# A change to a kernel

A Trainium2 kernel in raw Bass. Each change is traced through the code before it is run; then its result is given, and at the end why.

## The inputs

The reference program's inputs, by name, type and shape:

~~~text
L0_attn_inputs: float32 [1, 2048, 1024]
L0_attn_conv_w: float32 [3, 1024, 768]
L0_attn_conv_b: float32 [768]
L0_attn_wq: float32 [256, 16, 64]
L0_attn_bq: float32 [16, 64]
L0_attn_wk: float32 [256, 16, 64]
L0_attn_bk: float32 [16, 64]
L0_attn_wv: float32 [256, 16, 64]
L0_attn_bv: float32 [16, 64]
L0_attn_wo: float32 [16, 64, 256]
L0_attn_bo: float32 [256]
L0_attn_proj_w: float32 [256, 1024]
L0_attn_proj_b: float32 [1024]
L0_ffn_weight: float32 [1024, 1024]
L0_ffn_bias: float32 [1024]
L0_ffn_gate_w: float32 [8, 1024]
L0_ffn_in_channel_scale: float32 [8, 1024]
L0_ffn_out_channel_scale: float32 [8, 1024]
~~~

## The kernel

This version passes the check below. Parts that the changes do not touch are left out, as marked.

~~~python
from collections import namedtuple
from contextlib import ExitStack
import concourse.bass as bass
from concourse import mybir
F32 = mybir.dt.float32
F32R = mybir.dt.float32r
ALU = mybir.AluOpType
ACT = mybir.ActivationFunctionType
AX = mybir.AxisListType
P = 128
T = 2048
D = 1024
KD = D // P
# ... lines 14 to 18 left out
TAPS = 3
# ... lines 20 to 25 left out
SCALE = 0.125
HALF = 512
FTOK = 256
FT = FTOK // P
NG = T // FTOK
# ... lines 31 to 34 left out
def group_loop(eng, body):
    for g in range(NG):
        body(g, g % 2)
# ... lines 38 to 41 left out
def late(g):
    return isinstance(g, int) and g == NG - 1
def exists(g):
    return not isinstance(g, int) or 0 <= g < NG
SET_UP = ("first_loaded", "gate_loaded", "bias_loaded", "scales_loaded", "rows_zeroed", "adder_scales", "bias_halved", "w_signed",
          "w_loaded0", "w_loaded1", "w_loaded2", "w_loaded3")
Phase = namedtuple("Phase", "sync pool vector scalar tensor")
# ... lines 49 to 55 stand in the diff
    tag = f"f{turn + 1}"
    def sem(name):
        return sems.enter_context(nc.semaphore(f"{tag}_{name}"))
    first_loaded, gate_loaded, bias_loaded, scales_loaded, rows_zeroed, adder_scales, bias_halved, w_signed, *w_loaded = set_up
# ... lines 60 to 66 left out
    s_full, scaled, hi_done, lo_done = sem("s_full"), sem("scaled"), sem("hi_done"), sem("lo_done")
    o_full, o_copied = sem("o_full"), sem("o_copied")
    m_full, m_scaled = sem("m_full"), sem("m_scaled")
    res_loaded = [sem(f"res_loaded{t}") for t in range(FT)]
    res_biased, y_done = sem("res_biased"), sem("y_done")
    y_stored = [sem(f"y_stored{p}") for p in range(2)]
    if X is not None:
        n_stats, n_mean, n_var, n_rstd, y_normed = (sem(n) for n in ("n_stats", "n_mean", "n_var", "n_rstd", "y_normed"))
        n_full, n_copied, n_differenced = sem("n_full"), sem("n_copied"), sem("n_differenced")
    srcv = src.rearrange("(g t p) d -> g p t d", p=P, t=FT)
# ... lines 77 to 90 stand in the diff
    logT = sb("logT", [P, FTOK])
    four_to_one = sb("four_to_one", [P, E])
    rt4 = sb("rt4", [P, FT, P])
    rT = sb("rT", [P, 2, FTOK], F32R)
    r_max = sb("r_max", [P, FT])
    r_exp = sb("r_exp", [P, FT, E])
# ... lines 97 to 115 left out
    Xp = None if X is None else X[:].rearrange("p k (s m) -> p k s m", s=4)
    p_t, p_n, p_r, p_o, p_s, p_m = banks
# ... lines 118 to 127 left out
    def sync(sp):
        def load_x(g, p):
            if isinstance(g, int) and g in (2, 3):
                sp.wait_ge(t_full, 4 * g - 4)
            sp.dma_start(xin[:, p], srcv[g]).then_inc(x_loaded[p], 16)
        def load_tiles():
            sp.dma_start(xin[:, 0, 0, :], srcv[0][:, 0, :]).then_inc(first_loaded, 16)
            sp.dma_start(xin[:, 0, 1, :], srcv[0][:, 1, :]).then_inc(x_loaded[0], 16)
        def load_gate():
            sp.wait_ge(rows_zeroed, 1 + 2 * turn)
            sp.dma_start(gateT[:, 0:KD * E].rearrange("p (k e) -> p k e", e=E),
                         gate_t.rearrange("(k p) e -> p k e", p=P)).then_inc(gate_loaded, 16)
        def load_scales():
            sp.wait_ge(rows_zeroed, 2 + 2 * turn)
            for q in range(4):
                for rows, scales in zip(scale_rows, (ics, ocs)):
                    sp.dma_start(rows[32 * q:32 * q + E, :], scales).then_inc(scales_loaded, 16)
        def load_w(s):
            sp.dma_start(w_raw[:, 2 * s:2 * s + 2, :], wv[s]).then_inc(w_loaded[s], 16)
        def load_bias():
            sp.dma_start(hbias[:], bias.partition_broadcast(P)).then_inc(bias_loaded, 16)
        def load_res(g, t):
            if first_round(g):
                sp.wait_ge(adder_scales, 7 + 7 * turn)
            sp.dma_start(res[:, t, :], srcv[g][:, t, :]).then_inc(res_loaded[t], 16)
        def store(g, p):
            sp.wait_ge(y_done, 4 * g + 4)
            sp.dma_start(dstv[g], y[:, p]).then_inc(y_stored[p], 16)
# ... lines 156 to 168 left out
        def stored():
            for count in y_stored:
                sp.wait_ge(count, 16 * (NG // 2) + 1)
        return SyncSteps(load_x, load_tiles, load_gate, load_scales, load_w, load_bias, load_res, store, stored, body)
    def pool(pool):
        def zero_gate():
            pool.memset(gateT[:], 0.0).then_inc(rows_zeroed, 1)
        def zero_scales():
            pool.memset(scale_rows[0], 0.0)
            pool.memset(scale_rows[1], 0.0).then_inc(rows_zeroed, 1)
        def set_half():
            pool.memset(minus_half[:], -0.5).then_inc(consts, 1)
        def zero_routing():
            pool.memset(rt4[:], 0.0).then_inc(consts, 1)
            if X is not None:
                pool.memset(Xp[:, :, :, 0:1], 0.0).then_inc(consts, 1)
                pool.memset(Xp[:, :, :, ROW - 1:ROW], 0.0).then_inc(consts, 1)
        def halve_bias():
            pool.wait_ge(bias_loaded, 16 + 16 * turn)
            pool.tensor_scalar(hbias[:], hbias[:], 0.5, None, ALU.mult).then_inc(bias_halved, 1)
        def power(g):
            if first_round(g):
                pool.wait_ge(consts, 1)
            wait(pool, x_normed, g)
            pool.wait_ge(ln_var, g + 1)
            pool.tensor_tensor(rstd[:], vpe[:], minus_half[:], ALU.pow).then_inc(ln_rstd, 1)
        def body(g, p):
# ... lines 196 to 202 left out
            for q in range(4):
                t, h = q // 2, slice(q % 2 * HALF, q % 2 * HALF + HALF)
                pool.wait_ge(res_loaded[t], 16 * g + 16)
                pool.tensor_tensor(res[:, t, h], res[:, t, h], hbias[:, h], ALU.add).then_inc(res_biased, 1)
# ... lines 207 to 219 stand in the diff
            started = y_stored + ([n_full, n_copied, n_rstd, y_normed] if X is not None else [])
            for n, count in enumerate(started):
                dve.memset(start_cells[:, n:n + 1], 0.0).then_inc(count, 1)
        def constants():
            dve.tensor_reduce(four_to_one[:], ident[:].rearrange("p (q r) -> p r q", q=4)[:, 0:E, :], AX.X, ALU.add).then_inc(adder_scales, 1)
            for q in range(4):
                dve.memset(minus_low[32 * q:32 * q + 32, :], -1.0 if q % 2 else 0.0).then_inc(adder_scales, 1)
# ... lines 227 to 248 left out
        def stats(g, p):
            for t in range(FT):
                tile_stats(g, p, t)
            mean_var(g)
# ... lines 253 to 257 left out
        def normalise(g, p):
            for t in range(FT):
                normalise_tile(g, p, t)
        def round_scales():
# ... lines 262 to 267 left out
        def part_scales():
            dve.wait_ge(adder_scales, 6 + 7 * turn)
            for rows, high, out in zip(scale_rows, rounded, (ics3, ocs3)):
                last = dve.scalar_tensor_tensor(out[:], high[:].bitcast(F32), minus_low[:, 0:1], rows, ALU.mult, ALU.add)
            last.then_inc(adder_scales, 1)
        def softmax(g):
# ... lines 274 to 295 left out
        def scale(g, p, k):
            bank = scale_bank(g, k)
            dve.wait_ge(s_full, 8 * g + k + 1)
            dve.tensor_tensor(bank[:, FTOK:HALF], xT[p][:, k, :], bank[:, 0:FTOK], ALU.mult).then_inc(scaled, 1)
        def low(g, p, k):
            dve.wait_ge(hi_done, 8 * g + k + 1)
            wait(dve, m_full, 4 * g - 4)
            dve.tensor_tensor(a_lo[p][:, k, :], scale_bank(g, k)[:, FTOK:HALF], a_hi[p][:, k, :].bitcast(F32),
                              ALU.subtract).then_inc(lo_done, 1)
# ... lines 305 to 326 left out
        def last_stats(t):
# ... lines 328 to 336 left out
            dve.wait_ge(n_mean, NG + t)
            dve.wait_ge(n_rstd, NG + t)
            dve.tensor_scalar(nvpe[:, t:t + 1], nmv[:, t, 1:2], EPS, None, ALU.add).then_inc(n_var, 1)
        def last_normalise(t):
            dve.wait_ge(n_rstd, NG + t + 1)
            dve.tensor_scalar(res[:, t, :], y[:, (NG - 1) % 2, t, :], nmv[:, t, 0:1], nrstd[:, t:t + 1],
                              ALU.subtract, ALU.mult).then_inc(y_normed, 1)
        def difference(g, c):
            dve.wait_ge(n_copied, 4 * g + c + 2)
            dve.tensor_tensor(plane_part(g, c, slice(2, 4)), normed_planes(g, c)[:, :, 2:4, :], plane_part(g, c, slice(0, 2)),
                              ALU.subtract).then_inc(n_differenced, 1)
        def body(g, p):
            for q in range(4):
                if q == 0 and X is not None and exists(g - 1):
                    out_stats(g - 1, 1 - p)
                if exists(g + 1):
                    scale(g + 1, 1 - p, 2 * q)
                    if q:
# ... lines 355 to 361 stand in the diff
                if q == 0 and exists(g + 3):
                    normalise(g + 3, 1 - p)
                if q == 1 and exists(g + 2):
                    softmax(g + 2)
                if q == 2 and X is not None and exists(g - 1):
                    out_normalise(g - 1, 1 - p)
                if q == 3 and exists(g + 1):
                    low(g + 1, 1 - p, KD - 1)
                if q == 3:
                    for t in range(FT):
                        if exists(g + 4):
# ... lines 373 to 387 stand in the diff
                    if X is not None:
                        wait(dve, n_full, 4 * g - 3)
                    else:
                        wait(dve, y_stored[p], 8 * (g - p) + 1)
                dve.tensor_tensor(y[:, p, q // 2, q % 2 * HALF:q % 2 * HALF + HALF], p_m[:, q % 2, :],
# ... lines 393 to 399 stand in the diff
            wait(act, scaled, 8 * g - 16 + 2 * q + 2)
            bank = p_n if early(g) and q % 2 else p_t
            act.copy(xT[p][:, 2 * q:2 * q + 2, :], bank[:].rearrange("p (k t) -> p k t", k=2)).then_inc(t_copied, 1)
        def copy_logits(g):
            act.wait_ge(l_full, g + 1)
            act.copy(logT[:], p_r[:, 0:FTOK]).then_inc(l_copied, 1)
        def exponent(g):
            act.wait_ge(sm_step, 6 * g + 2)
            act.activation(r_exp[:], r_exp[:], ACT.Exp).then_inc(sm_exp, 1)
        def copy_routing(g, p):
            act.wait_ge(r_full, g + 1)
            act.copy(rT[:, p, :], p_r[:, 0:FTOK]).then_inc(r_copied, 1)
        def high(g, p, k):
            act.wait_ge(scaled, 8 * g + k + 1)
            wait(act, m_full, 4 * g - 4)
            act.copy(a_hi[p][:, k, :], scale_bank(g, k)[:, FTOK:HALF]).then_inc(hi_done, 1)
        def sign_w(k):
            act.wait_ge(w_loaded[k // 2], 16 + 16 * turn)
            act.activation(wsign[:, k, :], w_raw[:, k, :], ACT.Sign).then_inc(w_signed, 1)
        def copy_normed(g, c):
            act.wait_ge(n_full, 4 * g + c + 2)
            act.copy(plane_part(g, c, slice(0, 2)), normed_planes(g, c)[:, :, 0:2, :]).then_inc(n_copied, 1)
# ... lines 422 to 451 left out
    def tensor(pe):
# ... lines 453 to 465 left out
        def logits(g, p):
# ... lines 467 to 474 left out
        def logits_back(g):
# ... lines 476 to 481 left out
        def routing(g):
            pe.wait_ge(routing_ready, g + 1)
            for t in range(FT):
                last = pe.transpose(p_r[:, t * P:t * P + P], rt4[:, t, :], ident[:])
            last.then_inc(r_full, 1)
        def in_scale(g, p, k):
# ... lines 488 to 514 left out
        def normed(g, p, c):
# ... lines 516 to 527 left out
        def body(g, p):
            for q in range(4):
# ... lines 530 to 551 left out
                else:
# ... lines 553 to 558 left out
                    if q == 0 and exists(g + 2):
                        logits_back(g + 2)
                    if not first:
                        product(g, p, q, 4, KD)
                if q and exists(g + 3):
# ... lines 564 to 570 stand in the diff
                return nc.alloc_sbuf_tensor_at("f1_w_raw", shape, dt, offset=conv.at)
# ... lines 572 to 683 stand in the diff
STAGES = 3
RING = 3
# ... lines 686 to 691 stand in the diff
    def __init__(self, nc, sems, at, conv_w):
        def sem(name):
            return sems.enter_context(nc.semaphore(f"c_{name}"))
        def sb(name, shape, dt=F32, offset=None):
# ... lines 696 to 698 left out
            if offset is None:
                offset = self.end
                self.end += -(-size // 32) * 32
            return nc.alloc_sbuf_tensor_at(f"c_{name}", shape, dt, offset=offset)
        self.at = self.end = at
# ... lines 704 to 720 stand in the diff
        small = self.end
        self.bqs, self.bks, self.bvs, self.bos = (sb(n, [P, w], F32, small + 32 * i)
                                                  for i, (n, w) in enumerate((("bqs", KH), ("bks", KH), ("bvs", KH), ("bos", WC))))
        self.attention_biases = sem("attention_biases")
    def first_split_high(self, act, c):
        act.wait_ge(self.chunk_used, 16 * (UNITS_C - 1) + c // KQ * 8 + c % KQ + 1)
# ... lines 727 to 730 left out
    def first_split_low(self, dve, c):
        high, low = (x[:, c, :].rearrange("p (t s m) -> p t s m", t=GT, s=4) for x in self.xs)
        tokens = by_tile(self.Y[:, c, :, 0:GTOK // 4])
        dve.wait_ge(self.xs_hi, c + 1)
# ... lines 735 to 740 stand in the diff
            sp.wait_ge(self.filter_ready, 2 * (n - 2) + 2)
        elif n >= 2 * NCH + 2:
            sp.wait_ge(self.sum_made, 2 * (n - 2 - 2 * NCH) + 2)
        taps = slice(0, TAPS, 1 if j < 2 else 2)
        sp.dma_start(self.raw[:, h, taps, :], self.conv_w[c, h, :, taps, :]).then_inc(self.raw_loaded[h], 16)
    def outer_scale(self, act, n):
        h = n % 2
        act.wait_ge(self.raw_loaded[h], 16 * (n // 2) + 16)
        act.mul(self.raw[:, h, 2, :], self.raw[:, h, 2, :], 4.0).then_inc(self.outer_scaled, 1)
    def outer_sum(self, pool, n):
# ... lines 751 to 754 left out
            pool.wait_ge(self.raw_loaded[h], 16 * (n // 2) + 16)
        pool.tensor_tensor(self.raw[:, h, 0, :], self.raw[:, h, 0, :], self.raw[:, h, 2, :], ALU.add).then_inc(self.outer_made, 1)
# ... lines 757 to 772 stand in the diff
    w_loaded, w_hi, w_lo = [sem(f"w_loaded{m}") for m in range(len(attention_weights))], sem("w_hi"), sem("w_lo")
    raw_loaded, outer_made, sum_made = conv.raw_loaded, conv.outer_made, conv.sum_made
    filter_high, filter_ready, chunk_used = conv.filter_high, conv.filter_ready, conv.chunk_used
# ... lines 776 to 782 stand in the diff
        Xp = X[:].rearrange("p k (s m) -> p k s m", s=4)
        def plane(k, s, first=1):
            return Xp[:, k, s, first:first + QUADS4]
        def refill(r):
            return 4 * (r // 8) + r % 4, r // 4 % 2
        @block.sync
        def _(sp):
# ... lines 790 to 796 stand in the diff
                    sp.wait_ge(y_final, c + 1)
                    sp.wait_ge(first_taken, 2 * NCH + c + 1)
                    sp.wait_ge(y_added, 5 * c + 5)
# ... lines 800 to 806 stand in the diff
                sp.wait_ge(first_taken, 2 * NCH + c + 1)
                sp.wait_ge(y_added, 5 * c + 5)
                sp.dma_start(Yd[c], Y[:, c].rearrange("p s m -> p (s m)")).then_inc(y_stored, 16)
        @block.gpsimd
        def _(pool):
            def shift(k):
                wait(pool, plane_step, 7 * k - 5)
                pool.tensor_tensor(room[:, 0], plane(k, 3, 0), plane(k, 1, 0), ALU.add).then_inc(shifted, 1)
                wait(pool, plane_step, 7 * k - 3)
                pool.tensor_tensor(room[:, 1], plane(k, 0, 2), plane(k, 0), ALU.subtract).then_inc(shifted, 1)
            for k in range(KD):
                conv.outer_sum(pool, k + 2)
                shift(k)
            for n in range(KD + 2, 2 * NCH):
                conv.outer_sum(pool, n)
            for n in range(2 * NCH, 4 * NCH):
                conv.outer_sum(pool, n)
        @block.scalar
        def _(act):
            def high(n, f):
                i, h = 2 * n + f, n % 2
                if n < 4 * NCH:
                    act.wait_ge(sum_made, i - 4 * NCH + 1)
                    source = p_u[:, 2 * h + f, :]
# ... lines 831 to 837 stand in the diff
                act.copy(vh[:, 0, k, :], plane(k, 0)).then_inc(data_hi, 1)
                act.copy(vh[:, 1, k, :], plane(k, 3)).then_inc(data_hi, 1)
            def third_high(r):
                k, f = refill(r)
                act.wait_ge(chunk_used, 16 * (2 * NCH - 1) + r + 1)
                act.copy(vh[:, f, k, :], plane(k, 1 + f)).then_inc(data_hi, 1)
            def take_second(n):
                act.wait_ge(chunk_used, 16 * n + 16)
                wait(act, first_taken, n)
                act.mul(room[:, 2], p_m[:, n % 2, 1, :], 1.0 / 24).then_inc(second_taken, 1)
# ... lines 848 to 900 left out
            for n in range(4 * NCH + 2, PAIRS):
                for f in range(2):
                    high(n, f)
                if n % 2 and n >= 4 * NCH + 5:
                    m = (n - 4 * NCH - 5) // 2
                    act.wait_ge(w_loaded[m], 16)
# ... lines 907 to 919 stand in the diff
                dve.scalar_tensor_tensor(p_u[:, 1, :], room[:, 0], 4.0, w, ALU.mult, ALU.add).then_inc(plane_step, 1)
                dve.scalar_tensor_tensor(p0, p0, -3.0, r, ALU.mult, ALU.add).then_inc(plane_step, 1)
                dve.scalar_tensor_tensor(r, r, -5.0, room[:, 1], ALU.mult, ALU.add).then_inc(plane_step, 1)
                dve.wait_ge(plane_step, done + 2)
                dve.scalar_tensor_tensor(p1, p1, -4.0, p_u[:, 1, :], ALU.mult, ALU.add).then_inc(plane_step, 1)
                dve.wait_ge(plane_step, done + 3)
                dve.tensor_tensor(w, p_u[:, 0, :], p0, ALU.subtract).then_inc(plane_step, 1)
                dve.tensor_tensor(p0, p_u[:, 0, :], p0, ALU.add).then_inc(plane_step, 1)
            def sums(n):
                h = n % 2
                dve.wait_ge(outer_made, n + 1)
                if n < 2 * NCH + 2:
                    dve.wait_ge(plane_step, 7 * KD)
                else:
                    dve.wait_ge(filter_ready, 2 * n - 2)
                dve.tensor_tensor(p_u[:, 2 * h, :], raw[:, h, 0, :], raw[:, h, 1, :], ALU.add).then_inc(sum_made, 1)
                dve.tensor_tensor(p_u[:, 2 * h + 1, :], raw[:, h, 0, :], raw[:, h, 1, :], ALU.subtract).then_inc(sum_made, 1)
            def finish(n, f):
# ... lines 938 to 954 left out
            def add(n):
                j, c = n // NCH, n % NCH
                first, second = p_m[:, n % 2, 0, :], p_m[:, n % 2, 1, :]
                if j == 0:
                    dve.wait_ge(second_taken, n + 1)
                    dve.scalar_tensor_tensor(Y[:, c, 0], first, 1.0 / 24, room[:, 2], ALU.mult, ALU.add)
                    dve.scalar_tensor_tensor(Y[:, c, 3], first, 1.0 / 24, room[:, 2], ALU.mult, ALU.subtract).then_inc(first_taken, 1)
                if j == 1:
                    dve.wait_ge(second_taken, n + 1)
                    dve.scalar_tensor_tensor(second, first, -1.0 / 6, room[:, 1], ALU.mult, ALU.subtract).then_inc(y_added, 1)
                    dve.scalar_tensor_tensor(first, first, -1.0 / 6, room[:, 0], ALU.mult, ALU.add).then_inc(y_added, 1)
                    dve.wait_ge(y_scaled, c + 1)
                    dve.wait_ge(y_added, 5 * c + 1)
                    dve.tensor_tensor(Y[:, c, 1], second, Y[:, c, 1], ALU.add).then_inc(y_added, 1)
                    dve.tensor_tensor(Y[:, c, 3], second, Y[:, c, 3], ALU.add).then_inc(y_added, 1)
                    dve.wait_ge(y_added, 5 * c + 2)
                    dve.tensor_tensor(Y[:, c, 0], first, Y[:, c, 0], ALU.add).then_inc(y_added, 1)
                    dve.tensor_tensor(Y[:, c, 2], first, Y[:, c, 2], ALU.add).then_inc(first_taken, 1)
                if j == 2:
                    dve.wait_ge(chunk_used, 16 * n + 16)
# ... lines 975 to 983 stand in the diff
                    add((n - 3) // 2)
                finish(n, 1)
                if n - 2 < KD:
# ... lines 987 to 1011 left out
            for n in range(4 * NCH, PAIRS):
# ... lines 1013 to 1022 left out
                if n % 2 and n >= 4 * NCH + 5:
                    m = (n - 4 * NCH - 5) // 2
                    dve.wait_ge(w_hi, m + 1)
                    whole, high, low = w_parts[m]
# ... lines 1027 to 1032 left out
        def _(pe):
# ... lines 1034 to 1044 left out
            def product(n, h, f, q):
                j, c = n // NCH, n % NCH
                i, k = 4 * n + 2 * h + f, KQ * h + q
                slot, cols = i % RING, slice(q * P, q * P + P)
                start, stop = h == 0 and q == 0, h == 1 and q == KQ - 1
# ... lines 1050 to 1059 stand in the diff
                    last = pe.matmul(out, ring[:, slot, 1, cols], vh[:, f, k, :], start=False, stop=stop)
                last.then_inc(chunk_used, 1)
# ... lines 1062 to 1073 left out
GT = 4
GTOK = GT * P
AG = T // GTOK
# ... lines 1077 to 1089 left out
    after = [("wo", 0, m) for m in range(WC)]
    if not last:
        for n, part in enumerate((0, 2, 1, 3)):
            rounds[14 + n].append(("qk", 1, part))
        after = [("v", 1, n) for n in range(2 * GT)] + after
# ... lines 1095 to 1100 left out
    rounds, after = general(first, last)
# ... lines 1102 to 1106 left out
SECOND_FROM_CONV = dict(xT0=0, ics_hi=12288, rt4=16384, ocs_hi=20480, rT=24576, logT=26624, xT1=32768, ocs3=61440, ocs_raw=61440, a_hi0=65536, ics3=73728, ics_raw=73728,
                        a_lo0=77824, res=112640, oscale=120832, hbias=124928, a_hi1=129024, a_lo1=137216)
SECOND_SMALL = 94368
def attention_phase(nc, block, sems, conv, Yd, x1, x2, x_room, x_at, wp, bp, ident, second_phase):
    def sem(name):
        return sems.enter_context(nc.semaphore(f"a_{name}"))
# ... lines 1113 to 1127 left out
    with ExitStack() as ctx:
        def sb(name, shape, offset, dt=F32):
            return nc.alloc_sbuf_tensor_at(f"a_{name}", shape, dt, offset=conv.at + offset)
        def ps(name, shape):
            return ctx.enter_context(nc.psum_tensor(f"a_{name}", shape, F32))
# ... lines 1133 to 1149 left out
        wp_raw = sb("wp_raw", [P, WC, D], 96256)
        lo["wp"] = sb("wp_lo", [P, WC, D], 96256, F32R)
        hi["wp"] = sb("wp_hi", [P, WC, D], 104448, F32R)
        oT = [sb("oT_hi", [P, KH, GTOK], 112640, F32R), sb("oT_lo", [P, KH, GTOK], 129024, F32R)]
# ... lines 1154 to 1160 stand in the diff
        def second_sb(name, shape, dt=F32):
            if name in SECOND_AT:
# ... lines 1163 to 1188 left out
        def _(sp):
# ... lines 1190 to 1193 left out
            def load_x(g, t):
                n, room, before = place(g, t)
                if n < 2:
                    sp.wait_ge(x_stored[n], 64 * before + 1)
                for s, rows in enumerate(plane_rows):
                    sp.dma_start(room[rows, :], x1v[g, t, s]).then_inc(x_loaded[n], 16)
            def store_x(g, t):
                n, room, before = place(g, t)
# ... lines 1202 to 1255 left out
            for t in range(GT):
                n, _, before = place(AG - 1, t)
# ... lines 1258 to 1625 left out
def macaron_kernel(nc, x, conv_w, conv_b, wq, bq, wk, bk, wv, bv, wo, bo, wp, bp, w_t, bias, gate_t, ics, ocs, out):
    x1 = nc.dram_tensor("x_after_ffn1", (T, D), F32).ap()
    x2 = nc.dram_tensor("x_after_attention", (T, D), F32).ap()
    conv_out = nc.dram_tensor("conv_out", (NCH, P, T), F32).ap()
    with ExitStack() as sems, ExitStack() as ctx:
        ident = ctx.enter_context(nc.sbuf_tensor("ident", [P, P], F32))
        zeroed = sems.enter_context(nc.semaphore("zeroed"))
        set_up = [sems.enter_context(nc.semaphore(f"f_{name}")) for name in SET_UP]
        with nc.Block() as block:
            @block.gpsimd
            def _(pool):
                pool.memset(ident[:], 0.0).then_inc(zeroed, 1)
                pool.wait_ge(zeroed, 1)
                pool.affine_select(out=ident[:], in_=ident[:], compare_op=ALU.not_equal, fill=1.0, base=0,
                                   pattern=[[-1, P]], channel_multiplier=1)
        x_at = nc.sbuf_base
# ... lines 1642 to 1652 stand in the diff
    import concourse.bacc as _bacc
    from concourse import mybir as _mybir
# ... lines 1655 to 1674 left out
    for name, value in laid.items():
        value = _np.ascontiguousarray(value)
        arrays[f"in_{name}_dram"] = value
        args.append(nc.dram_tensor(f"in_{name}_dram", value.shape, _mybir.dt.from_np(value.dtype), kind="ExternalInput").ap())
    args.append(nc.dram_tensor("out_0_dram", (T, D), _mybir.dt.float32, kind="ExternalOutput").ap())
# ... lines 1680 to 1682 left out
~~~

## The check

Each version is built for the chip and then run in the instruction-level simulator with its race detector on. The run must end, and the outputs must be finite and agree with the reference within bounds. A version can fail by a data race, a semaphore race, a deadlock, NaN or inf, wrong values, a read of memory that it has not written, or a refusal by the build. The simulator fills memory that was never written with NaN and refuses most reads of bytes that still belong to an earlier tile.

## Change 1, to the kernel above

~~~diff
--- before.py
+++ after.py
@@ -49,7 +49,7 @@
 SyncSteps = namedtuple("SyncSteps", "load_x load_tiles load_gate load_scales load_w load_bias load_res store stored body")
 PoolSteps = namedtuple("PoolSteps", "zero_gate zero_scales set_half zero_routing power halve_bias body")
 VectorSteps = namedtuple("VectorSteps", "start constants tile_stats mean_var stats normalise_tile normalise round_scales part_scales "
-                                        "softmax scale low last_stats last_normalise difference body")
+                                        "softmax scale low last_stats last_normalise difference n_differenced body")
 ScalarSteps = namedtuple("ScalarSteps", "copy_t sign_w copy_logits exponent copy_routing high copy_normed body")
 TensorSteps = namedtuple("TensorSteps", "transposes logits logits_back routing in_scale normed body")
 def feed_forward(nc, sems, set_up, turn, src, dst, w_t, bias, gate_t, ics, ocs, ident, X, conv, sb, banks):
@@ -77,14 +77,16 @@
     dstv = dst.rearrange("(g t p) d -> g p t d", p=P, t=FT)
     wv = w_t.rearrange("(s k p) o -> s p k o", k=2, p=P)
     wsign, w_raw = sb("wsign", [P, KD, D], F32R), sb("w_raw", [P, KD, D])
-    a_hi = [sb(f"a_hi{p}", [P, KD, FTOK], F32R) for p in range(2)]
-    a_lo = [sb(f"a_lo{p}", [P, KD, FTOK], F32R) for p in range(2)]
+    a_hi = [sb("a_hi0", [P, KD, FTOK], F32R)]
+    a_lo = [sb("a_lo0", [P, KD, FTOK], F32R)]
     xT = [sb(f"xT{p}", [P, KD, FTOK]) for p in range(2)]
     xin = sb("xin", [P, 2, FT, D])
+    ics3 = sb("ics3", [P, D], F32R)
+    a_hi.append(sb("a_hi1", [P, KD, FTOK], F32R))
+    a_lo.append(sb("a_lo1", [P, KD, FTOK], F32R))
     y = sb("y", [P, 2, FT, D])
     res = sb("res", [P, FT, D])
     oscale = sb("oscale", [P, 2, HALF])
-    ics3 = sb("ics3", [P, D], F32R)
     ocs3 = sb("ocs3", [P, D], F32R)
     hbias = sb("hbias", [P, D])
     gateT = sb("gateT", [P, (KD - 1) * E + QROWS])
@@ -207,13 +209,14 @@
                 pool.wait_ge(res_biased, 4 * g + q + 1)
                 pool.wait_ge(m_scaled, 4 * g + q + 1)
                 pool.tensor_tensor(y[:, p, t, h], y[:, p, t, h], res[:, t, h], ALU.add).then_inc(y_done, 1)
-                if q == 0 and X is not None and late(g):
+                if q == 1 and X is not None and late(g):
                     conv.outer_sum(pool, 0)
-                    conv.outer_sum(pool, 1)
                 if q >= 2 and X is not None and late(g):
                     t = q - 2
                     pool.wait_ge(n_var, NG + t)
                     pool.tensor_tensor(nrstd[:, t:t + 1], nvpe[:, t:t + 1], minus_half[:, t:t + 1], ALU.pow).then_inc(n_rstd, 1)
+                if q == 2 and X is not None and late(g):
+                    conv.outer_sum(pool, 1)
         return PoolSteps(zero_gate, zero_scales, set_half, zero_routing, power, halve_bias, body)
     def vector(dve):
         def start():
@@ -355,7 +358,11 @@
                         low(g + 1, 1 - p, 2 * q - 1)
                 if q == 3 and X is not None and exists(g - 1):
                     difference(g - 1, 0)
+                    if late(g):
+                        conv.first_filter(dve, 0, 0)
                     difference(g - 1, 1)
+                    if late(g):
+                        conv.first_filter(dve, 0, 1)
                 if exists(g + 1):
                     scale(g + 1, 1 - p, 2 * q + 1)
                     low(g + 1, 1 - p, 2 * q)
@@ -373,15 +380,13 @@
                             tile_stats(g + 4, p, t)
                         if X is not None and exists(g - 1):
                             difference(g - 1, 2 + t)
+                        if X is not None and late(g):
+                            (last_stats, last_normalise)[t](0)
                     if exists(g + 4):
                         mean_var(g + 4)
-                if q == 2 and X is not None and late(g):
-                    dve.wait_ge(scaled, 8 * NG)
-                    for i in range(RING):
-                        conv.first_filter(dve, i // 2, i % 2)
-                if q == 3 and X is not None and late(g):
-                    last_stats(0)
-                    last_normalise(0)
+                if q == 1 and X is not None and late(g):
+                    dve.wait_ge(n_differenced, 4 * (NG - 2))
+                    conv.early_data(dve, Xp, 0)
                 dve.wait_ge(m_full, 4 * g + q + 1)
                 dve.wait_ge(o_copied, 4 * g + q + 1)
                 if q == 0:
@@ -393,7 +398,7 @@
                                   oscale[:, q % 2, :], ALU.mult).then_inc(m_scaled, 1)
         return VectorSteps(start, constants, tile_stats, mean_var, stats, normalise_tile, normalise, round_scales, part_scales,
                            softmax, scale, low, None if X is None else last_stats, None if X is None else last_normalise,
-                           None if X is None else difference, body)
+                           None if X is None else difference, None if X is None else n_differenced, body)
     def scalar(act):
         def copy_t(g, p, q):
             act.wait_ge(t_full, 4 * g + q + 1)
@@ -564,7 +569,7 @@
                     transposes(g + 3, 1 - p, (0, 1, 3)[q - 1])
         return TensorSteps(transposes, logits, logits_back, routing, in_scale, normed, body)
     return Phase(sync, pool, vector, scalar, tensor)
-def first_phase(nc, sems, set_up, x, x1, w_t, bias, gate_t, ics, ocs, ident, X, conv):
+def first_phase(nc, block, sems, set_up, x, x1, w_t, bias, gate_t, ics, ocs, ident, X, conv, conv_banks):
     with ExitStack() as ctx:
         def sb(name, shape, dt=F32):
             if name == "w_raw":
@@ -572,112 +577,127 @@
             return ctx.enter_context(nc.sbuf_tensor(f"f1_{name}", shape, dt))
         def ps(name, shape):
             return ctx.enter_context(nc.psum_tensor(f"f1_{name}", shape, F32))
-        banks = tuple(ps(name, [P, HALF]) for name in ("p_t", "p_n", "p_r", "p_o")) + (ps("p_s", [P, 2, HALF]), ps("p_m", [P, 2, HALF]))
+        p_s = conv_banks[:, 0]
+        banks = (ps("p_t", [P, HALF]), ps("p_n", [P, HALF]), conv_banks[:, 1, 0, :], conv_banks[:, 1, 1, :], p_s, ps("p_m", [P, 2, HALF]))
+        Xp = X[:].rearrange("p k (s m) -> p k s m", s=4)
         first = feed_forward(nc, sems, set_up, 0, x, x1, w_t, bias, gate_t, ics, ocs, ident, X, conv, sb, banks)
-        with nc.Block() as block:
-            @block.sync
-            def _(sp):
-                f = first.sync(sp)
-                f.load_tiles()
-                f.load_x(1, 1)
-                f.load_gate()
-                f.load_scales()
-                f.load_w(0)
-                f.load_w(1)
-                f.load_bias()
-                f.load_x(2, 0)
-                f.load_w(2)
-                f.load_w(3)
-                for t in range(FT):
-                    f.load_res(0, t)
-                f.load_x(3, 1)
-                group_loop(sp, f.body)
-                f.store(NG - 1, (NG - 1) % 2)
-                f.stored()
-            @block.gpsimd
-            def _(pool):
-                f = first.pool(pool)
-                f.zero_gate()
-                f.zero_scales()
-                f.set_half()
-                f.zero_routing()
-                f.power(0)
-                f.power(1)
-                f.halve_bias()
-                f.power(2)
-                group_loop(pool, f.body)
-            @block.vector
-            def _(dve):
-                f = first.vector(dve)
-                f.start()
-                f.constants()
-                for g in (0, 1):
-                    f.stats(g, g)
-                    f.normalise(g, g)
-                f.round_scales()
-                f.part_scales()
-                f.softmax(0)
-                f.stats(2, 0)
-                for k in range(KD):
-                    f.scale(0, 0, k)
-                    if k:
-                        f.low(0, 0, k - 1)
-                f.low(0, 0, KD - 1)
-                f.normalise(2, 0)
-                f.softmax(1)
-                f.stats(3, 1)
-                group_loop(dve, f.body)
-                for c in range(2):
-                    f.difference(NG - 1, c)
-                f.last_stats(1)
-                f.last_normalise(1)
-                for c in range(2, 4):
-                    f.difference(NG - 1, c)
-            @block.scalar
-            def _(act):
-                f = first.scalar(act)
-                for q in range(4):
-                    f.copy_t(0, 0, q)
-                f.sign_w(0)
-                f.sign_w(1)
-                f.copy_logits(0)
-                for q in range(4):
-                    f.copy_t(1, 1, q)
-                f.sign_w(2)
-                f.exponent(0)
-                f.sign_w(3)
-                f.copy_routing(0, 0)
-                for k in range(KD):
-                    f.high(0, 0, k)
-                f.copy_logits(1)
-                for k in range(4, KD):
-                    f.sign_w(k)
-                f.exponent(1)
-                for q in range(4):
-                    f.copy_t(2, 0, q)
-                group_loop(act, f.body)
-                for c in range(4):
-                    f.copy_normed(NG - 1, c)
-            @block.tensor
-            def _(pe):
-                f = first.tensor(pe)
-                for q in range(4):
-                    f.transposes(0, 0, q)
-                f.logits(0, 0)
-                for q in range(4):
-                    f.transposes(1, 1, q)
-                    if q == 0:
-                        f.logits_back(0)
-                f.routing(0)
-                for k in range(2):
-                    f.in_scale(0, 0, k)
-                f.logits(1, 1)
-                for k in range(2, KD):
-                    f.in_scale(0, 0, k)
-                f.logits_back(1)
-                group_loop(pe, f.body)
-                for c in range(4):
-                    f.normed(NG - 1, (NG - 1) % 2, c)
+        @block.sync
+        def _(sp):
+            f = first.sync(sp)
+            f.load_tiles()
+            f.load_x(1, 1)
+            f.load_gate()
+            f.load_scales()
+            f.load_w(0)
+            f.load_w(1)
+            f.load_bias()
+            f.load_x(2, 0)
+            f.load_w(2)
+            f.load_w(3)
+            for t in range(FT):
+                f.load_res(0, t)
+            f.load_x(3, 1)
+            group_loop(sp, f.body)
+            conv.load(sp, 2)
+            f.store(NG - 1, (NG - 1) % 2)
+            conv.load(sp, 3)
+        @block.gpsimd
+        def _(pool):
+            f = first.pool(pool)
+            f.zero_gate()
+            f.zero_scales()
+            f.set_half()
+            f.zero_routing()
+            f.power(0)
+            f.power(1)
+            f.halve_bias()
+            f.power(2)
+            group_loop(pool, f.body)
+        @block.vector
+        def _(dve):
+            f = first.vector(dve)
+            f.start()
+            f.constants()
+            for g in (0, 1):
+                f.stats(g, g)
+                f.normalise(g, g)
+            f.round_scales()
+            f.part_scales()
+            f.softmax(0)
+            f.stats(2, 0)
+            for k in range(KD):
+                f.scale(0, 0, k)
+                if k:
+                    f.low(0, 0, k - 1)
+            f.low(0, 0, KD - 1)
+            f.normalise(2, 0)
+            f.softmax(1)
+            f.stats(3, 1)
+            group_loop(dve, f.body)
+            conv.early_data(dve, Xp, 1)
+            f.last_stats(1)
+            for c in range(2):
+                f.difference(NG - 1, c)
+            f.last_normalise(1)
+            for i in range(2):
+                conv.first_filter(dve, 1, i)
+            conv.early_data(dve, Xp, 2)
+            for c in range(2, 4):
+                f.difference(NG - 1, c)
+            conv.early_data(dve, Xp, 3)
+            dve.wait_ge(f.n_differenced, 4 * NG)
+            for half in range(2):
+                conv.late_data(dve, Xp, half)
+        @block.scalar
+        def _(act):
+            f = first.scalar(act)
+            for q in range(4):
+                f.copy_t(0, 0, q)
+            f.sign_w(0)
+            f.sign_w(1)
+            f.copy_logits(0)
+            for q in range(4):
+                f.copy_t(1, 1, q)
+            f.sign_w(2)
+            f.exponent(0)
+            f.sign_w(3)
+            f.copy_routing(0, 0)
+            for k in range(KD):
+                f.high(0, 0, k)
+            f.copy_logits(1)
+            for k in range(4, KD):
+                f.sign_w(k)
+            f.exponent(1)
+            for q in range(4):
+                f.copy_t(2, 0, q)
+            group_loop(act, f.body)
+            for c in range(4):
+                f.copy_normed(NG - 1, c)
+        @block.tensor
+        def _(pe):
+            f = first.tensor(pe)
+            for q in range(4):
+                f.transposes(0, 0, q)
+            f.logits(0, 0)
+            for q in range(4):
+                f.transposes(1, 1, q)
+                if q == 0:
+                    f.logits_back(0)
+            f.routing(0)
+            for k in range(2):
+                f.in_scale(0, 0, k)
+            f.logits(1, 1)
+            for k in range(2, KD):
+                f.in_scale(0, 0, k)
+            f.logits_back(1)
+            group_loop(pe, f.body)
+            for k in range(KD):
+                for n in range(2):
+                    conv.early_product(pe, p_s[:, n, 0:EARLY], k, n)
+                if k in (1, 3):
+                    f.normed(NG - 1, (NG - 1) % 2, k - 1)
+                    f.normed(NG - 1, (NG - 1) % 2, k)
+    return first
 QUADS4 = T // 4
 ROW = QUADS4 + 2
 KQ = KD // 2
@@ -686,6 +706,7 @@
 PAIRS = STAGES * NCH * 2
 ENTRIES = 2 * PAIRS
 UNITS_C = STAGES * NCH
+EARLY = (NG - 2) * (FTOK // 4)
 def by_tile(planes):
     return planes.rearrange("p s (t m) -> p t s m", t=GT)
 class Convolution:
@@ -704,17 +725,17 @@
         self.vh = sb("vh", [P, 2, KD, QUADS4], F32R)
         self.vf = sb("vf", [P, 2, KD, QUADS4], F32, self.end)
         self.vl = sb("vl", [P, 2, KD, QUADS4], F32R)
+        self.raw = sb("raw", [P, 2, TAPS, KQ * P])
         self.ring_f = sb("ring_f", [P, RING, 2, KQ * P], F32, self.end)
         self.ring = sb("ring", [P, RING, 2, KQ * P], F32R)
         self.room = sb("room", [P, 3, QUADS4])
-        self.raw = sb("raw", [P, 2, TAPS, KQ * P])
         self.Y = sb("Y", [P, NCH, 4, QUADS4])
         self.cb, self.ncb = sb("cb", [P, NCH]), sb("ncb", [P, NCH])
         self.conv_w = conv_w
         self.raw_loaded = [sem(f"raw_loaded{h}") for h in range(2)]
         self.outer_scaled, self.outer_made, self.sum_made = sem("outer_scaled"), sem("outer_made"), sem("sum_made")
         self.filter_high, self.filter_ready = sem("filter_high"), sem("filter_ready")
-        self.chunk_used = sem("chunk_used")
+        self.chunk_used, self.data_ready = sem("chunk_used"), sem("data_ready")
         self.first_taken, self.y_final, self.y_stored = sem("first_taken"), sem("y_final"), sem("y_stored")
         self.xs = [sb("xs_hi", [P, NCH, GTOK], F32R, at), sb("xs_lo", [P, NCH, GTOK], F32R, at + 4 * 2 * KD * QUADS4)]
         self.xs_hi, self.xs_lo = sem("xs_hi"), sem("xs_lo")
@@ -735,6 +756,26 @@
         dve.tensor_tensor(low, tokens, high.bitcast(F32), ALU.subtract).then_inc(self.xs_lo, 1)
     def used(self, i):
         return 8 * (i // 2 + 1) if i < 4 else 4 * (i + 1)
+    def half(self, i):
+        slot, part = ((0, 0), (1, 0), (0, 1), (1, 1), (2, 0), (2, 1))[i % (2 * RING)]
+        return self.ring_f[:, slot, part, :]
+    def slot_free(self, i):
+        last = 2 * PAIRS // STAGES
+        return self.used(last - (4, 3, 1)[i - last] if i < last + RING else i - RING)
+    def first_data(self, dve, Xp, ks, cols):
+        quads = slice(cols.start + 1, cols.stop + 1)
+        for f in range(2):
+            dve.scalar_tensor_tensor(self.vf[:, f, ks, cols], Xp[:, ks, 2, quads], -2.0 if f else 2.0, Xp[:, ks, 3, quads],
+                                     ALU.mult, ALU.add).then_inc(self.data_ready, ks.stop - ks.start)
+    def early_data(self, dve, Xp, pair):
+        self.first_data(dve, Xp, slice(2 * pair, 2 * pair + 2), slice(0, EARLY))
+    def late_data(self, dve, Xp, half):
+        self.first_data(dve, Xp, slice(KQ * half, KQ * half + KQ), slice(EARLY, QUADS4))
+    def early_product(self, pe, out, k, f):
+        i, q = k // KQ * 2 + f, k % KQ
+        pe.wait_ge(self.filter_ready, i + 1)
+        pe.wait_ge(self.data_ready, k // 2 * 4 + 2 * f + 2)
+        pe.matmul(out, self.half(i)[:, q * P:q * P + P], self.vf[:, f, k, 0:EARLY], start=k == 0, stop=k == KD - 1)
     def load(self, sp, n):
         j, c, h = n // (2 * NCH), n // 2 % NCH, n % 2
         if 2 <= n < 2 * NCH + 2 or n >= 4 * NCH + 2:
@@ -757,16 +798,16 @@
     def first_filter(self, dve, n, f):
         i, h = 2 * n + f, n % 2
         dve.wait_ge(self.outer_made, n + 1)
-        if i >= RING:
-            dve.wait_ge(self.chunk_used, self.used(i - RING))
-        dve.scalar_tensor_tensor(self.ring_f[:, i % RING, 0, :], self.raw[:, h, 1, :], -2.0 if f else 2.0, self.raw[:, h, 0, :],
+        if i >= 2 * RING:
+            dve.wait_ge(self.chunk_used, self.used(i - 2 * RING))
+        dve.scalar_tensor_tensor(self.half(i), self.raw[:, h, 1, :], -2.0 if f else 2.0, self.raw[:, h, 0, :],
                                  ALU.mult, ALU.add).then_inc(self.filter_ready, 1)
-def conv_phase(nc, block, sems, conv, conv_b, Yd, X, attention_weights, x_room, biases):
+def conv_phase(nc, block, sems, conv, conv_b, Yd, X, attention_weights, x_room, biases, p_m, first):
     def sem(name):
         return sems.enter_context(nc.semaphore(f"c_{name}"))
     bias_loaded, bias_negated = sem("bias_loaded"), sem("bias_negated")
     shifted, plane_step = sem("shifted"), sem("plane_step")
-    data_hi, data_ready = sem("data_hi"), sem("data_ready")
+    data_hi, data_ready = sem("data_hi"), conv.data_ready
     second_taken = sem("second_taken")
     y_scaled, y_added = sem("y_scaled"), sem("y_added")
     first_taken, y_final, y_stored = conv.first_taken, conv.y_final, conv.y_stored
@@ -776,7 +817,6 @@
     vh, vf, vl, ring_f, ring, room, raw, Y = conv.vh, conv.vf, conv.vl, conv.ring_f, conv.ring, conv.room, conv.raw, conv.Y
     cb, ncb, used = conv.cb, conv.ncb, conv.used
     with ExitStack() as ctx:
-        p_m = ctx.enter_context(nc.psum_tensor("c_p_m", [P, 2, 2, QUADS4], F32))
         p_u = ctx.enter_context(nc.psum_tensor("c_p_u", [P, 4, QUADS4], F32))
         w_parts = [(X[:, 2 * n + 1, 0:w.shape[1]], x_room[:, 2 * n, 0:w.shape[1]], x_room[:, 2 * n + 1, 0:w.shape[1]])
                    for n, w in enumerate(attention_weights)]
@@ -790,7 +830,7 @@
             sp.dma_start(cb[:], conv_b).then_inc(bias_loaded, 16)
             for to, of in zip((conv.bqs, conv.bks, conv.bvs, conv.bos), biases):
                 sp.dma_start(to[:], of).then_inc(conv.attention_biases, 16)
-            for n in range(2, PAIRS):
+            for n in range(4, PAIRS):
                 conv.load(sp, n)
                 c = (n - 4 * NCH - 4) // 2
                 if n >= 4 * NCH + 4 and n % 2 == 0:
@@ -800,7 +840,7 @@
                     sp.dma_start(Yd[c], Y[:, c].rearrange("p s m -> p (s m)")).then_inc(y_stored, 16)
                 m = (n - 4 * NCH - 3) // 2
                 if n >= 4 * NCH + 3 and n % 2 and m < len(attention_weights):
-                    sp.wait_ge(data_ready, 32 + (6, 8, 14, 16)[m])
+                    sp.wait_ge(data_ready, 48 + (6, 8, 14, 16)[m])
                     sp.dma_start(w_parts[m][0], attention_weights[m]).then_inc(w_loaded[m], 16)
             for c in range(NCH - 2, NCH):
                 sp.wait_ge(y_final, c + 1)
@@ -831,7 +871,7 @@
                 else:
                     act.wait_ge(raw_loaded[h], 16 * (n // 2) + 16)
                     source = raw[:, h, 2 * f, :]
-                act.wait_ge(chunk_used, used(i - RING))
+                act.wait_ge(chunk_used, conv.slot_free(i))
                 act.copy(ring[:, i % RING, 0, :], source).then_inc(filter_high, 1)
             def second_high(k):
                 act.wait_ge(plane_step, 7 * k + 7)
@@ -907,13 +947,10 @@
                     act.copy(w_parts[m][1], w_parts[m][0]).then_inc(w_hi, 1)
         @block.vector
         def _(dve):
-            def first_data(k):
-                w, r = plane(k, 3), plane(k, 2)
-                dve.scalar_tensor_tensor(vf[:, 0, k, :], r, 2.0, w, ALU.mult, ALU.add).then_inc(data_ready, 1)
-                dve.scalar_tensor_tensor(vf[:, 1, k, :], r, -2.0, w, ALU.mult, ALU.add).then_inc(data_ready, 1)
             def planes(k):
                 done = 7 * k
                 p0, p1, r, w = (plane(k, s) for s in range(4))
+                dve.wait_ge(data_ready, 16 + 8 * (k // KQ) + 8)
                 dve.wait_ge(shifted, 2 * k + 2)
                 wait(dve, plane_step, done)
                 dve.scalar_tensor_tensor(p_u[:, 0, :], p1, -3.0, w, ALU.mult, ALU.add).then_inc(plane_step, 1)
@@ -975,9 +1012,6 @@
                     dve.wait_ge(y_added, 5 * c + 5)
                     dve.scalar_tensor_tensor(Y[:, c, 0], first, 0.25, Y[:, c, 0], ALU.mult, ALU.add).then_inc(first_taken, 1)
                     dve.tensor_tensor(Y[:, c, 3], second, Y[:, c, 3], ALU.add).then_inc(y_final, 1)
-            for k in range(KD):
-                first_data(k)
-            finish(1, 1)
             for n in range(2, 2 * NCH):
                 finish(n, 0)
                 if n % 2 and n >= 3:
@@ -1050,10 +1084,11 @@
                 if q == 0:
                     pe.wait_ge(filter_ready, i + 1)
                 if c == 0:
-                    pe.wait_ge(data_ready, 16 * j + (2 * k + f if j == 0 else 8 * h + 4 * f + q) + 1)
+                    pe.wait_ge(data_ready, 16 * (j + 1) + 8 * h + 4 * f + (q + 1 if j else KQ))
                 out = p_m[:, n % 2, f, :]
                 if j == 0:
-                    last = pe.matmul(out, ring_f[:, slot, 0, cols], vf[:, f, k, :], start=start, stop=stop)
+                    quads = slice(0 if c else EARLY, QUADS4)
+                    last = pe.matmul(out[:, quads], conv.half(i)[:, cols], vf[:, f, k, quads], start=start, stop=stop)
                 else:
                     pe.matmul(out, ring[:, slot, 0, cols], vh[:, f, k, :], start=start, stop=False)
                     pe.matmul(out, ring[:, slot, 0, cols], vl[:, f, k, :], start=False, stop=False)
@@ -1154,7 +1189,7 @@
         small = conv.end - conv.at
         bqs, bks, bvs, bos = conv.bqs, conv.bks, conv.bvs, conv.bos
         mask = sb("mask", [P, P], small + 128)
-        order = conv.room[:, 2, 0:P]
+        order = conv.room[:, 2, QUADS4 - P:QUADS4]
         p_s, p_t, p_g = ps("p_s", [P, 2, HALF]), ps("p_t", [P, 2, HALF]), ps("p_g", [P, 2, HALF])
         p_o = ps("p_o", [P, 2, HALF])
         small_at = [conv.at + SECOND_SMALL]
@@ -1642,11 +1677,14 @@
         with nc.sbuf_tensor("X", [P, KD, 4 * ROW], F32) as X:
             x_room = nc.alloc_sbuf_tensor_at("x_room", [P, KD, 4 * ROW], F32R, offset=x_at)
             conv = Convolution(nc, sems, nc.sbuf_base, conv_w)
-            first_phase(nc, sems, set_up, x, x1, w_t, bias, gate_t, ics, ocs, ident, X, conv)
             def second_phase(sb, banks):
                 return feed_forward(nc, sems, set_up, 1, x2, out, w_t, bias, gate_t, ics, ocs, ident, None, None, sb, banks)
             with nc.Block() as block:
-                conv_phase(nc, block, sems, conv, conv_b, conv_out, X, (wq, wk, wv, wo), x_room, (bq, bk, bv, bo))
+                shared = ExitStack()
+                conv_banks = shared.enter_context(nc.psum_tensor("c_p_m", [P, 2, 2, QUADS4], F32))
+                first = first_phase(nc, block, sems, set_up, x, x1, w_t, bias, gate_t, ics, ocs, ident, X, conv, conv_banks)
+                conv_phase(nc, block, sems, conv, conv_b, conv_out, X, (wq, wk, wv, wo), x_room, (bq, bk, bv, bo), conv_banks, first)
+                shared.close()
                 attention_phase(nc, block, sems, conv, conv_out, x1, x2, x_room, x_at, wp, bp, ident, second_phase)
 def kernel(**inputs):
     import numpy as _np
~~~

### Trace

1. The diff, hunk by hunk.
- `VectorSteps` gains `n_differenced`.
- `feed_forward` reorders `a_hi`, `a_lo`, `ics3` in SBUF.
- The pool `body` moves `outer_sum(0)` to q 1 and `outer_sum(1)` to q 2.
- The vector `body` spreads `first_filter(0, ·)`, `early_data(0)`, `last_stats(0)` and `last_normalise(0)` over group 7.
- `first_phase` loses its own `nc.Block()`, takes `p_s`, `p_r`, `p_o` from `conv_banks`, drops `f.stored()`, adds `conv.load` 2 and 3, and adds early and late data and early products.
- `Convolution` swaps `raw` before the ring and adds `half`, `slot_free`, `first_data`, `early_product`.
- `first_filter` uses six halves.
- `conv_phase` gets `p_m` and `first`, loads from 4, shifts the `data_ready` counts, and loses `first_data` and `finish(1, 1)`.
- `order` moves to the end of `room[:, 2]`.
- The kernel puts all three phases in one block.

2. SBUF addresses, bytes per partition from `conv.at`, going by the sizes. First phase: `wsign` 0–32768, `a_hi0` to 40960, `a_lo0` to 49152, `xT` to 65536, `xin` to 81920, `ics3` to 86016, `a_hi1` to 94208, `a_lo1` to 102400, `y` to 118784, `res` to 126976. Convolution: `vh` 0–32768, `vf` 32768–65536, `raw` to 77824, ring to 90112, `room` to 96256, then `Y`. The 96256 agrees with `wp_raw` at 96256.

3. Is `early_data(0)` in group 7, q 1 safe? It writes `vf[:, 0, 0:2]` at 32768–36864 (in `a_hi0`) and `vf[:, 1, 0:2]` at 49152–53248 (in `xT0`). Both belonged to group 6. The vector engine waited `m_full` ≥ 29 at q 0 of group 7, and the tensor engine completes matmuls in order, so product(6) is over. It reads `X` columns 0–383, six groups, after `n_differenced` ≥ 24. `difference(5, ·)` ran at g = 6, which makes 24. Closed.

4. Are the filter halves free? `half(0)` is 77824–79872 in `xin`, and `half(1)` is 81920–83968 in `ics3`. Their last users are the transposes and `in_scale` of group 7. `scale(7, 1, k)` waits `s_full` up to 64, in g = 6, before `first_filter(0, 0)` at g = 7, q 3. `half(2)` and `half(3)` are 79872 and 83968, in the same tensors. No fault here.

5. `data_ready` counts. Each `early_data` adds 2 + 2, so four make 16. `early_product` waits `k // 2 * 4 + 2 * f + 2`: k = 0, f = 0 gives 2, and k = 7, f = 1 gives 16. Late data adds 4 four times, to 32. The j = 0 product waits 20, 24, 28, 32 for (h, f). Later stages shift from 16j to 16(j+1), and the weight loads from 32 to 48. These agree.

6. PSUM. `early_product` writes columns 0–383 of banks `conv_banks[:, 0, f]` with start at k 0. The later product of chunk 0 writes columns 384–511 with its own start. The Trainium skill's PSUM page says that `first_mm` clears bits over the bank and not data, so the finished early columns survive. The scale banks were last read by `low(7, ·)`, which precedes the vector engine's `data_ready` increments. Sound.

7. The removed block. Its end stood between every first-phase access and every convolution access; now each engine runs straight on. The pool queue after `group_loop` goes to `conv.outer_sum(pool, k + 2)` and `shift(k)`. With k = 0, `shift` starts with `wait(pool, plane_step, 7 * k - 5)`, a target of -5, which no increment need meet. It then reads `plane(0, 3, 0)` and `plane(0, 1, 0)`, each 512 columns of `X`, into `room[:, 0]`.

8. Does something earlier on the pool queue cover the last columns of `X`? `outer_sum(2)` needs `raw_loaded[0]` for load 2. That load waits `filter_ready` ≥ 2, which is `first_filter(0, 1)` at g = 7, q 3. Group 7's part of `X` is written by `copy_normed(7, c)` and `difference(7, c)`, all issued on the vector engine after `group_loop`, thus after `first_filter(0, 1)`. The pool's own waits in its last body include `res_biased`, `m_scaled` ≤ 32, and `n_var` up to NG + 1 in q 3. None of these follows `difference(7, 2)` or `difference(7, 3)`. Lines 751 to 754 of `outer_sum` are partly left out, but they are unchanged.

9. So what orders the two? `planes` got the new line `dve.wait_ge(data_ready, 16 + 8 * (k // KQ) + 8)`, but it is on the vector engine, and `shift` has no counterpart. The pool reads columns 448–511 of `X` planes 3 and 1 while the vector engine may have yet to write the last of plane 3. `planes(0)` in turn waits `shifted`, which comes from the pool, so it cannot hold the pool back. This is an unordered write and read on every build; the bytes may also be still unwritten.

10. Does the write to `room` (90112–96256) hit live data as well? It lies in `a_hi1` and `a_lo1` of group 7. The pool waited `m_scaled` ≥ 32 in its last body, which follows `m_full` 32 and the end of the products. That part is ordered.

11. `f.stored()` is gone; who waits for the last store? `f.store(NG - 1, ...)` issues the DMA of `y[:, 1]`, 110592–118784, into `x1`. The parameter `first` of `conv_phase` is used in none of its changed lines, so `stored()` is not called there. The convolution's `y_stored` is another semaphore, `c_y_stored`. `last_normalise` writes `res`, so nothing there waits for the store of `y`.

12. The consequence: `add(1)` writes `Y[:, 1, 3]`, at 110592–112640, and `add(2)` writes `Y[:, 2, 0]`, while nothing printed waits on that DMA's own semaphore. The attention phase loads `x1` in the same block as well, and its printed waits name only its own stores. The DMA page of the Trainium skill says that a dependent DMA needs the first one's completion semaphore, and that sharing a queue does not order them.

13. The `order` slice is 95744–96256. `SECOND_SMALL` starts at 94368, and the rest of its list is left out, so this stays open without weight.

14. Ranking. The first exposure is the pool's `shift(0)` reading `X` unordered with a `difference` of group 7. The missing wait on the last store's own semaphore, at `Y` and at `x1`, stays open. The first is an unordered access regardless of timing, so the race detector should report a data race. An unwritten read or NaN from the same early `shift` is the nearest alternative.

Verdict before the run: it fails with a data race (chance of passing: 4 in 100).

### Result

The version failed with a data race.

~~~text
RaceCondition: Single-core race (core 0)
READ(X) without proper synchronization with prior op WRITE(X) which is DVE instruction #458, but this READ is only synchronized with DVE instructions through #453.
Prior Instruction I-1326 : DVE TensorTensor wait:S[f1_n_copied]>=32 out=[dt.float32@X_set+1509:[[16448, 128], [2056, 4], [514, 2], [1, 32]]] in=[dt.float32@f1_p_n_set+64:[[512, 128], [128, 4], [1, 64]], dt.float32@X_set+481:[[16448, 128], [2056, 4], [514, 2], [1, 32]]] op=AluOpType.subtract  update:S[f1_n_differenced]++1
Current Instruction I-3431 :  PL TensorTensor out=[dt.float32@c_room_76_set:[[1536, 128], [1, 512]]] in=[dt.float32@X_set+1542:[[16448, 128], [1, 512]], dt.float32@X_set+514:[[16448, 128], [1, 512]]] op=AluOpType.add  update:S[c_shifted]++1
~~~

## Trying a fix

Steps 7 to 9 found this: the unsynchronised READ(X) is `shift(0)`, offsets 1542 and 514, and the prior WRITE(X) is DVE #458, a last-group `difference` waiting `f1_n_copied` 32. The pool needs `late_data`'s increments, as `planes` waits. Step 11's store of `y` also gets its completion wait before `Y` is written.

~~~diff
--- before.py
+++ after.py
@@ -851,4 +851,5 @@
         def _(pool):
             def shift(k):
+                pool.wait_ge(data_ready, 16 + 8 * (k // KQ) + 8)
                 wait(pool, plane_step, 7 * k - 5)
                 pool.tensor_tensor(room[:, 0], plane(k, 3, 0), plane(k, 1, 0), ALU.add).then_inc(shifted, 1)
@@ -1013,4 +1014,5 @@
                     dve.scalar_tensor_tensor(Y[:, c, 0], first, 0.25, Y[:, c, 0], ALU.mult, ALU.add).then_inc(first_taken, 1)
                     dve.tensor_tensor(Y[:, c, 3], second, Y[:, c, 3], ALU.add).then_inc(y_final, 1)
+            first.sync(dve).stored()
             for n in range(2, 2 * NCH):
                 finish(n, 0)
~~~

`late_data` follows the wait for `n_differenced` 32, so `data_ready` 24 covers every write of `X`. Its producers do not wait for `shift`, so no cycle arises. `stored()` on the vector queue waits 65 on both store semaphores before any `add`, and `y_final` carries that order to the attention loads. The risks are other first-phase buffers or banks that the removed block end used to order, in lines left out. Chance of passing: 77 in 100.

The patched version passed the check.

The run confirms that the version passes with both waits; it was not run on a chip. The wait in `shift` cures the reported race. It also holds `shift(0)` behind `late_data` reads that need no order with it; waiting on `n_differenced` would keep that overlap. `stored()`, tested alone by no run, could stand just before `add(0)`, sparing `finish(2, 0)` its wait.

## Why change 1 failed

The deciding rule, that a read must be synchronised with the prior write, is the message's. In the original kernel the end of the first phase's own `nc.Block()` separated `shift` from the last group's writes, and change 1 removed it without giving the pool a wait that reaches them. A chip could be harmed: by the Trainium skill's architecture page, engines run in parallel and synchronise only through semaphores (not run).

The trace in hindsight. The verdict before the run was right; steps 7 to 9 decided it. Step 7's "every convolution access" is too wide: before the change, `conv.outer_sum(pool, 0)`, `conv.outer_sum(pool, 1)` and three `conv.first_filter` calls already ran inside the first phase's block. Step 8 is false in "all issued on the vector engine": `copy_normed(7, c)` is issued on the scalar engine, after `f.normed`, which follows early products that wait `filter_ready` ≥ 2. Step 9's "columns 448–511" overshoots: group 7 fills `Xp` indices 449–512 and the read covers 0–511, so the overlap is quads 448–510.

The runs settle the `shift` race. The message names only `X`, and the patched version added both waits at once, so these two runs do not tell whether the store wait of steps 11 and 12 is needed. Step 12 rightly leaves out `add(0)`: its `Y[:, 0, 3]` at 102400 lies in `y[:, 0]`, the source of group 6's store, for which `out_normalise(6, 0)` already waits on the vector engine. Step 12 rests partly on left-out lines of the attention phase; step 13 was left open.

To carry over. When two phases are merged into one block, check for each engine that each read of the earlier phase's data is ordered after its last writer, and that each write over the earlier phase's bytes is ordered after their last reads and writes there, DMAs included. A wait added on one engine (here `data_ready` in `planes`) does not cover another engine that touches the same data, unless that engine is itself ordered after the wait.
